# A change to a kernel

A Trainium2 kernel in Tile for eight cores. Each change is traced through the code before it is run; then its result is given, and at the end why.

## The inputs

From the reference program:

~~~python
kernel_name = 'mk_adj_resnorm_d2_adj_128_1c81bb'
~~~

The reference program's inputs, by name, type and shape, before any split over the cores:

~~~text
x: bfloat16 [2708, 128]
adj: bfloat16 [2708, 2708]
L0_gnn_msg_w: bfloat16 [128, 256]
L0_gnn_msg_b: bfloat16 [128]
L0_gnn_upd_w: bfloat16 [128, 256]
L0_gnn_upd_b: bfloat16 [128]
L0_gnn_ln_w: bfloat16 [128]
L0_gnn_ln_b: bfloat16 [128]
L1_gnn_Wq: bfloat16 [128, 128]
L1_gnn_bq: bfloat16 [128]
L1_gnn_Wk: bfloat16 [128, 128]
L1_gnn_bk: bfloat16 [128]
L1_gnn_Wv: bfloat16 [128, 128]
L1_gnn_bv: bfloat16 [128]
L1_gnn_Ws: bfloat16 [128, 128]
L1_gnn_bs: bfloat16 [128]
L1_gnn_Wb: bfloat16 [384, 1]
~~~

## The kernel

This version passes the check below. Parts that the changes do not touch are left out, as marked.

~~~python
import contextlib
import numpy as np
import ml_dtypes
import concourse.bass as bass
import concourse.tile as tile
from concourse import mybir
BF = mybir.dt.bfloat16
F32 = mybir.dt.float32
U16 = mybir.dt.uint16
I16 = mybir.dt.int16
I32 = mybir.dt.int32
U8 = mybir.dt.uint8
A = mybir.AluOpType
AX = mybir.AxisListType
ACT = mybir.ActivationFunctionType
N = 2708
D = 128
NC = 8
R = 339
P = 113
T = 3
LAST = N - R
DUP = 7 * R - LAST
COLS = NC * R
SEG = 170
NSEG = 16
K = 24
NE = 8
E = NE * 128
ECAP = 1020
LMAX = 60.0
H, C = 4, 32
def input_shard_spec():
    return {}
def kernel(tc, ins, outs):
    nc = tc.nc
# ... lines 37 to 68 left out
    with contextlib.ExitStack() as es:
        cpool = es.enter_context(tc.sbuf_pool(name="cpool", bufs=1))
# ... lines 71 to 74 left out
        def small():
            return ps_s.tile([128, 512], F32, name="ps_small")
        def big():
            return ps_b.tile([128, 512], F32, name="ps_big")
        def acc():
            return ps_a.tile([128, 512], F32, name="ps_acc")
        keyb = [cpool.tile([128, N], F32, name=f"key{t}") for t in range(2)]
        key = [keyb[t % 2][0:P] for t in range(T)]
        wide = cpool.tile([128, N], F32, name="wide")
        iotae = cpool.tile([P, E], I16, name="iotae")
        pexp = cpool.tile([128, 1], F32, name="pexp")
        CH = [(0, 4 * SEG), (4 * SEG, 8 * SEG), (8 * SEG, N)]
        def key_cols(t, c0, c1):
            lo = key[t][:].bitcast(U16).rearrange("p (c two) -> p c two", two=2)[:, :, 0]
            nc.gpsimd.iota(lo[:, c0:c1], pattern=[[1, c1 - c0]], base=c0 + (DUP if c0 >= 7 * R else 0), channel_multiplier=0)
        for c0, c1 in ((0, 4 * SEG), (4 * SEG, 8 * SEG), (8 * SEG, 7 * R), (7 * R, N)):
            key_cols(0, c0, c1)
# ... lines 92 to 95 left out
        adjb = [cpool.tile([128, N], BF, name=f"adj{t}") for t in range(T)]
        adjt = [a[0:P] for a in adjb]
        cbf = cpool.tile([128, cw], BF, name="cbf")
        xall = cpool.tile([P, NC, T, D], BF, name="xall")
        xo = cpool.tile([P, T, D], BF, name="xo")
        own = cpool.tile([P, T], F32, name="own")
        wmu = cpool.tile([128, 2, 256], BF, name="wmu")
        eidx = cpool.tile([128, NE], F32, name="eidx")
        w1 = cpool.tile([128, 5, 128], BF, name="w1")
        brow = cpool.tile([128, 7, 128], BF, name="brow")
        nc.vector.memset(brow[:], 0.0)
        bcol = cpool.tile([128, 3], BF, name="bcol")
        bc = cpool.tile([P, 5, 128], BF, name="bc")
# ... lines 109 to 141 left out
        def at(when, fn, *args):
            steps.append((when, len(steps), fn, args))
        def emit():
            for _, _, fn, args in sorted(steps, key=lambda e: e[:2]):
                fn(*args)
            steps.clear()
        V, S, G, PE = nc.vector, nc.scalar, nc.gpsimd, nc.tensor
        def lnorm_stats(src, name):
            st = wk.tile([P, nc.vector.BN_STATS_DIM], F32, name=name + "_st")
            mv = wk.tile([P, nc.vector.BN_AGGR_DIM], F32, name=name + "_mv")
            rs = wk.tile([P, 1], F32, name=name + "_rs")
            nc.vector.bn_stats(out=st[:], in_=src)
            nc.vector.bn_aggr(out=mv[:], in_=st[:])
            nc.gpsimd.tensor_scalar(out=rs[:], in0=mv[:, 1:2], scalar1=1e-5, scalar2=None, op0=A.add)
            nc.gpsimd.tensor_tensor(out=rs[:], in0=rs[:], in1=pexp[0:P], op=A.pow)
            return mv, rs
        fj = cpool.tile([P, N], BF, name="fj")
        cneg = cpool.tile([128, 2], F32, name="cneg")
        nc.vector.memset(cneg[:, 1:2], -LMAX)
        x1T = cpool.tile([128, T, 128], BF, name="x1T")
        nc.vector.memset(x1T[:, :, P:128], 0.0)
        lflag = cpool.tile([H, 1], BF, name="lflag")
        M = [cpool.tile([P, E], BF, name=f"M{t}") for t in range(T)]
        MT = [cpool.tile([128, NE, P], BF, name=f"MT{t}") for t in range(T)]
        MTa = [cpool.tile([128, NE, P], BF, name=f"MTa{t}") for t in range(T)]
        idxl = [cpool.tile([128, NE * 8], U16, name=f"idxl{t}") for t in range(T)]
        aii = [cpool.tile([P, 1], F32, name=f"aii{t}") for t in range(T)]
        dia = [cpool.tile([P, P], BF, name=f"dia{t}") for t in range(T)]
        W = 3 * K + 3
        tab = [cpool.tile([P, W], BF, name=f"tab{t}") for t in range(T)]
        rid = cpool.tile([P, 1], F32, name="rid")
# ... lines 173 to 175 left out
        cand = [cpool.tile([P, NSEG * 8], F32, name=f"cand{t}") for t in range(T)]
        deg = cpool.tile([P, T], F32, name="deg")
        ncap = cpool.tile([P, T], F32, name="ncap")
        sel = [cpool.tile([128, NE, 3], BF, name=f"sel{t}") for t in range(T)]
        selb = [cpool.tile([128, NE, W], BF, name=f"selb{t}") for t in range(T)]
        top = [cpool.tile([P, K], F32, name=f"top{t}") for t in range(T)]
        def halves(a, ty):
            return a[:].bitcast(ty).rearrange("p (k two) -> p k two", two=2)
        def key_copy(t, c0, c1, eng=S):
            (S.copy if eng is S else eng.tensor_copy)(out=halves(key[t], BF)[:, c0:c1, 1], in_=adjt[t][:, c0:c1])
        def seg_max(t, s):
            V.max(out=cand[t][:, 8 * s:8 * s + 8], in_=key[t][:, s * SEG:min(N, (s + 1) * SEG)])
        cnd = [cpool.tile([P, NSEG * 8], F32, name=f"cnd{t}") for t in range(T)]
        off = [cpool.tile([P, 2], F32, name=f"off{t}") for t in range(T)]
        dist = [cpool.tile([P, E], BF, name=f"dist{t}") for t in range(2)]
        po_t, kb_t, ohk_t, prod_t, rhs_t, pi_t, pq_t = {}, {}, {}, {}, {}, {}, {}
        def edge_chain(t, w):
            val = halves(top[t], BF)[:, :, 1]
            def c_cnd():
                V.scalar_tensor_tensor(out=cnd[t][:], in0=halves(cand[t], U16)[:, :, 0], scalar=own[:, t:t + 1], in1=cand[t][:], op0=A.not_equal, op1=A.mult)
            def c_max(k):
                V.max(out=top[t][:, 8 * k:8 * k + 8], in_=cnd[t][:])
            def c_rep(k):
                V.match_replace(out=cnd[t][:], in_to_replace=top[t][:, 8 * k:8 * k + 8], in_values=cnd[t][:], imm_value=0.0)
            def c_deg():
                vj = wk.tile([P, K], F32, name="vj")
                V.tensor_scalar(out=vj[:], in0=val, scalar1=0.0, scalar2=0.0, op0=A.is_gt, op1=A.add, accum_out=deg[:, t:t + 1])
            def c_degb():
                degb = po_t[t, 0] = wk.tile([P, 1], BF, name="degb")
                V.tensor_copy(out=degb[:], in_=deg[:, t:t + 1])
            def c_pre():
                degb = po_t[t, 0]
                po = po_t[t] = small()
                PE.matmul(po[0:P, 1:2], lhsT=cv["nsum"][0:P, 0:P], rhs=degb[:], start=True, stop=True)
                PE.matmul(po[0:P, 0:1], lhsT=cv["tri"][0:P, 0:P], rhs=degb[:], start=True, stop=True)
            def c_tab():
                b8 = top[t][:].bitcast(U8).rearrange("p (k four) -> p four k", four=4)
                G.tensor_copy(out=tab[t][:, 0:2 * K].rearrange("p (b k) -> p b k", b=2), in_=b8[:, 0:2, :])
                G.tensor_copy(out=tab[t][:, 2 * K:3 * K], in_=val)
            def c_off():
                V.tensor_copy(out=off[t][:], in_=po_t[t][0:P, 0:2])
            def c_off16():
                off16 = wk.tile([P, 1], U16, name="off16")
                V.tensor_copy(out=off16[:], in_=off[t][:, 0:1])
                V.tensor_copy(out=tab[t][:, 3 * K:3 * K + 2], in_=off16[:].bitcast(U8))
            def c_dist(h):
                S.activation(out=dist[t % 2][:, h * 512:(h + 1) * 512], in_=iotae[:, h * 512:(h + 1) * 512], func=ACT.Abs, bias=off[t][:, 1:2])
            def c_m(h):
                V.tensor_scalar(out=M[t][:, h * 512:(h + 1) * 512], in0=dist[t % 2][:, h * 512:(h + 1) * 512], scalar1=deg[:, t:t + 1], scalar2=None, op0=A.is_lt)
            def c_sel(h):
                pq = big()
                for i in range(4):
                    j = 4 * h + i
                    PE.matmul(pq[:, i * W:(i + 1) * W], lhsT=M[t][:, j * 128:(j + 1) * 128], rhs=tab[t][:], start=True, stop=True)
                S.copy(out=selb[t][:, 4 * h:4 * h + 4].rearrange("p a b -> p (a b)"), in_=pq[:, 0:4 * W])
            def c_kk():
                kk = kb_t[t, 0] = wk.tile([128, NE], F32, name="kk")
                V.scalar_tensor_tensor(out=kk[:], in0=selb[t][:, :, 3 * K + 1], scalar=-256.0, in1=eidx[:], op0=A.mult, op1=A.add)
            def c_kb():
                kb = kb_t[t] = wk.tile([128, NE], BF, name="kb")
                V.tensor_tensor(out=kb[:], in0=kb_t[t, 0][:], in1=selb[t][:, :, 3 * K], op=A.subtract)
            def c_ohk():
                ohk = ohk_t[t] = wk.tile([128, NE, K], BF, name="ohk")
                V.tensor_tensor(out=ohk[:], in0=cv["iotak"].unsqueeze(1).to_broadcast([128, NE, K]),
                                in1=kb_t[t][:].unsqueeze(2).to_broadcast([128, NE, K]), op=A.is_equal)
            def c_prod(b0, b1):
                if b0 == 0:
                    prod_t[t] = wk.tile([128, NE, 3, K], BF, name="prod")
                V.tensor_tensor(out=prod_t[t][:, :, b0:b1], in0=selb[t][:, :, b0 * K:b1 * K].rearrange("p i (b k) -> p i b k", b=b1 - b0),
                                in1=ohk_t[t][:].unsqueeze(2).to_broadcast([128, NE, b1 - b0, K]), op=A.mult)
            def c_sum(b0, b1):
                with nc.allow_low_precision("one nonzero term a sum"):
                    V.tensor_reduce(out=sel[t][:, :, b0:b1], in_=prod_t[t][:, :, b0:b1], axis=AX.X, op=A.add)
            def c_rhs():
                rhs2 = rhs_t[t] = wk.tile([128, 2, NE, 8], BF, name="rhs2")
                V.tensor_tensor(out=rhs2[:], in0=sel[t][:, :, 0:2].rearrange("p i b -> p b i").unsqueeze(3).to_broadcast([128, 2, NE, 8]),
                                in1=cv["maskg2"].rearrange("p (b g) -> p b g", b=2).unsqueeze(2).to_broadcast([128, 2, NE, 8]), op=A.mult)
            def c_idx():
                pi = small()
                for b in range(2):
                    PE.matmul(pi[:, 0:NE * 8], lhsT=cv["r16"], rhs=rhs_t[t][:, b].rearrange("p a b -> p (a b)"), start=(b == 0), stop=(b == 1))
                V.tensor_copy(out=idxl[t][:], in_=pi[:, 0:NE * 8])
# ... lines 258 to 282 left out
            at(w[2] + (2.4, 2.35, 2.4)[t], c_idx)
            at(w[2] + 2.7, lambda: G.indirect_copy(G0[t][:, 0:ECAP], dT[:], idxl[t][:], True))
        def mt_build(t, h):
            pt = big()[:].bitcast(BF)
            for i in range(4):
                PE.transpose(pt[:, i * 114:i * 114 + P], M[t][:, (4 * h + i) * 128:(4 * h + i + 1) * 128], ident[0:P, 0:P])
            S.copy(out=MT[t][:, 4 * h:4 * h + 4], in_=pt[:, 0:4 * 114].rearrange("k (s p) -> k s p", s=4)[:, :, 0:P])
        def mta_build(t, eng, h0, h1):
            eng.tensor_tensor(out=MTa[t][:, h0:h1], in0=MT[t][:, h0:h1], in1=sel[t][:, h0:h1, 2].unsqueeze(2).to_broadcast([128, h1 - h0, P]), op=A.mult)
        def diagonal(t):
            cdj = wk.tile([P, NSEG * 8], F32, name="cdj")
            V.scalar_tensor_tensor(out=cdj[:], in0=halves(cand[t], U16)[:, :, 0], scalar=own[:, t:t + 1], in1=halves(cand[t], BF)[:, :, 1],
                                   op0=A.is_equal, op1=A.mult, accum_out=aii[t][:])
            S.mul(out=dia[t][:], in_=ident[0:P, 0:P], mul=aii[t][:])
        NG = 4 * T
        NF = NG + 3 * T
        fl = cpool.tile([P, NF + 2 * T], F32, name="fl")
        flb = cpool.tile([P, NF + 2 * T], BF, name="flb")
        fs = cpool.tile([1, 2], F32, name="fs")
        def negatives(t, i):
            n = N // 4
            V.tensor_scalar(out=fj[:, i * n:(i + 1) * n], in0=adjt[t][:, i * n:(i + 1) * n], scalar1=0.0, scalar2=0.0, op0=A.min, op1=A.add,
                            accum_out=fl[:, 4 * t + i:4 * t + i + 1])
        def row_flags(t):
            cval = halves(cand[t], BF)[:, :, 1]
            o = NG + 3 * t
            S.activation(out=fj[:, 0:NSEG], in_=cval[:, 7::8], func=ACT.Sign, accum_out=fl[:, o:o + 1])
            S.activation(out=fj[:, 0:NSEG * 8], in_=cval, func=ACT.Sign, accum_out=fl[:, o + 1:o + 2])
            S.activation(out=fl[:, o + 2:o + 3], in_=off[t][:, 1:2], func=ACT.Relu, scale=-1.0, bias=ncap[:, t:t + 1])
            S.activation(out=fl[:, NF + t:NF + t + 1], in_=aii[t][:], func=ACT.Sign)
        def edge_caps():
            G.tensor_scalar(out=ncap[:], in0=deg[:], scalar1=-2.0 * ECAP, scalar2=None, op0=A.add)
        def core_flag():
            S.copy(out=fl[:, NF + T:NF + 2 * T], in_=deg[:])
            S.activation(out=flb[:, 0:NG], in_=fl[:, 0:NG], func=ACT.Sign, scale=-1.0)
            S.copy(out=flb[:, NG:NF + 2 * T], in_=fl[:, NG:NF + 2 * T])
            pf = small()
            PE.matmul(pf[0:1, 0:NF + 2 * T], lhsT=trii1[0:P], rhs=flb[:], start=True, stop=True)
            S.activation(out=fj[0:1, 0:2 * T], in_=pf[0:1, NF:NF + 2 * T], func=ACT.Copy, scale=-1.0, accum_out=fs[:, 0:1])
            S.activation(out=fj[0:1, 0:NF], in_=pf[0:1, 0:NF], func=ACT.Copy, accum_out=fs[:, 1:2])
            S.activation(out=yo[0:1, T * D:T * D + 1], in_=fs[:, 1:2], func=ACT.Sign, bias=fs[:, 0:1])
        G0 = [cpool.tile([128, E], BF, name=f"G0_{t}") for t in range(T)]
        for t in range(T):
            nc.vector.memset(G0[t][:, ECAP:E], 0.0)
        aggT = cpool.tile([128, T, 128], BF, name="aggT")
        nc.vector.memset(aggT[:, :, P:128], 0.0)
        x1 = cpool.tile([P, T, D], BF, name="x1")
        xb = cpool.tile([P, T, D], F32, name="xb")
        dT = cpool.tile([128, COLS], BF, name="dT")
        wT = cpool.tile([128, 4, 128], BF, name="wT")
        xoT = cpool.tile([128, T, 128], BF, name="xoT")
        nc.vector.memset(xoT[:, :, P:128], 0.0)
        s_sb = cpool.tile([P, T, D], BF, name="s_sb")
        gd = cpool.tile([P, T, D], BF, name="gd")
        def weights(w):
            pw = small()[:].bitcast(BF)
            for i in range(2):
                PE.transpose(pw[:, i * 128:(i + 1) * 128], wmu[:, w, i * 128:(i + 1) * 128], ident)
            S.copy(out=wT[:, 2 * w:2 * w + 2].rearrange("p a b -> p (a b)"), in_=pw[:, 0:256])
        def own_xT():
            px = small()[:].bitcast(BF)
            for t in range(T):
                PE.transpose(px[:, t * 114:t * 114 + P], xo[:, t, :], ident[0:P, 0:P])
            S.copy(out=xoT[:, :, 0:P], in_=px[:, 0:342].rearrange("k (t p) -> k t p", t=T)[:, :, 0:P])
        def own_s():
            psx = small()
            for t in range(T):
                o = psx[:, t * D:(t + 1) * D]
                PE.matmul(o, lhsT=xoT[:, t], rhs=wT[:, 0], start=True, stop=False)
                PE.matmul(o, lhsT=cv["row0"], rhs=brow[:, 0], start=False, stop=True)
            S.copy(out=s_sb[:].rearrange("p t d -> p (t d)"), in_=psx[0:P, 0:T * D])
        def own_d_msg():
            psd = small()
            for t in range(T):
                o = psd[:, t * D:(t + 1) * D]
                PE.matmul(o, lhsT=ident[0:P, :], rhs=s_sb[:, t], start=True, stop=False)
                PE.matmul(o, lhsT=xoT[:, t], rhs=wT[:, 1], start=False, stop=True)
            S.activation(out=gd[:].rearrange("p t d -> p (t d)"), in_=psd[0:P, 0:T * D], func=ACT.Gelu)
        xt_t = {}
        def d_xT(s):
            pt = big()[:].bitcast(BF)
            xt = xt_t[s] = wk.tile([128, 2 * T, P], BF, name="xt")
            for i in range(2 * T):
                PE.transpose(pt[:, i * 114:i * 114 + P], xall[:, s + i // T, i % T, :], ident[0:P, 0:P])
            S.copy(out=xt[:], in_=pt[:, 0:6 * 114].rearrange("k (s p) -> k s p", s=2 * T)[:, :, 0:P])
        def d_rows(s, h):
            pd = big()
            PE.matmul(pd[:, 0:R], lhsT=wT[:, 1], rhs=xt_t[s][:, h * T:(h + 1) * T], start=True, stop=True)
            S.copy(out=dT[:, (s + h) * R:(s + h + 1) * R].rearrange("k (p t) -> k t p", t=T),
                   in_=pd[:, 0:R].rearrange("k (t p) -> k t p", t=T))
        def w_prep():
            G.tensor_copy(out=w1[:, 2].rearrange("k (c h) -> k c h", h=H), in_=w1[:, 4].rearrange("k (h c) -> k c h", h=H))
            G.tensor_copy(out=brow[0:1, 4].rearrange("k (c h) -> k c h", h=H), in_=brow[0:1, 6].rearrange("k (h c) -> k c h", h=H))
        def x_bias():
            for t in range(T):
                G.tensor_tensor(out=xb[:, t], in0=xo[:, t], in1=bc[:, 1], op=A.add)
        pa_t, pm_t = {}, {}
        pp_t = {}
        def l0_pre(t, h):
            pm = pp_t[t, h] = acc() if (t, h) == (T - 1, 0) else big()
            for i in range(4):
                j = 4 * h + i
                PE.matmul(pm[:, i * D:(i + 1) * D], lhsT=M[t][:, j * 128:(j + 1) * 128], rhs=s_sb[:, t], start=(i == 0), stop=False)
        def l0_msg(t, h):
            msg = pm_t[t, h] = wk.tile([128, 4, D], BF, name=f"msg{h}")
            if (t, h) not in pp_t:
                l0_pre(t, h)
            pm = pp_t[t, h]
            for i in range(4):
                j = 4 * h + i
                PE.matmul(pm[:, i * D:(i + 1) * D], lhsT=G0[t][:, j * 128:(j + 1) * 128], rhs=ident, start=False, stop=(i == 3))
            S.activation(out=msg[:].rearrange("p a b -> p (a b)"), in_=pm[:], func=ACT.Gelu)
        def l0_agg(t, h):
            if h == 0:
                pa_t[t] = acc()
            for i in range(4):
                PE.matmul(pa_t[t][:, 0:P], lhsT=pm_t[t, h][:, i], rhs=MTa[t][:, 4 * h + i], start=(h == 0 and i == 0), stop=False)
            if h == 1:
                PE.matmul(pa_t[t][:, 0:P], lhsT=gd[:, t], rhs=dia[t][:], start=False, stop=True)
                S.copy(out=aggT[:, t, 0:P], in_=pa_t[t][:, 0:P])
        h_t = [cpool.tile([P, D], F32, name=f"h{t}") for t in range(T)]
        st_t = {}
        def u_gelu(t):
            pu = small()
            o = pu[:, 0:D]
            PE.matmul(o, lhsT=xoT[:, t], rhs=wT[:, 2], start=True, stop=False)
            PE.matmul(o, lhsT=cv["row0"], rhs=brow[:, 1], start=False, stop=False)
            PE.matmul(o, lhsT=aggT[:, t], rhs=wT[:, 3], start=False, stop=True)
            S.activation(out=h_t[t][:], in_=pu[0:P, 0:D], func=ACT.Gelu)
        def u_add(t):
            V.tensor_tensor(out=h_t[t][:], in0=h_t[t][:], in1=xo[:, t], op=A.add)
        def u_stats(t, n):
            st = st_t[t, n] = wk.tile([P, V.BN_STATS_DIM], F32, name=f"st{n}")
            V.bn_stats(out=st[:], in_=h_t[t][:])
        def u_aggr(t, n):
            mv = st_t[t, n, "mv"] = wk.tile([P, V.BN_AGGR_DIM], F32, name=f"mv{n}")
            V.bn_aggr(out=mv[:], in_=st_t[t, n][:])
        def u_rstd(t, n):
            rs = st_t[t, n, "rs"] = wk.tile([P, 1], F32, name=f"rs{n}")
            (V if t == T - 1 else G).tensor_scalar(out=rs[:], in0=st_t[t, n, "mv"][:, 1:2], scalar1=1e-5, scalar2=None, op0=A.add)
            G.tensor_tensor(out=rs[:], in0=rs[:], in1=pexp[0:P], op=A.pow)
        def u_ln1a(t):
            V.scalar_tensor_tensor(out=h_t[t][:], in0=h_t[t][:], scalar=st_t[t, 0, "mv"][:, 0:1], in1=bc[:, 0], op0=A.subtract, op1=A.mult)
        def u_ln1b(t):
            V.scalar_tensor_tensor(out=h_t[t][:], in0=h_t[t][:], scalar=st_t[t, 0, "rs"][:], in1=xb[:, t], op0=A.mult, op1=A.add)
        def u_ln2(t):
            V.tensor_scalar(out=x1[:, t], in0=h_t[t][:], scalar1=st_t[t, 1, "mv"][:, 0:1], scalar2=st_t[t, 1, "rs"][:], op0=A.subtract, op1=A.mult)
        def u_out(t):
            pt = small()[:].bitcast(BF)
            PE.transpose(pt[:, 0:P], x1[:, t], ident[0:P, 0:P])
            V.tensor_copy(out=x1T[:, t, 0:P], in_=pt[:, 0:P])
        def layer0(t, m0, m1, a0, a1, g, u, r1, r2):
            at(m0, l0_msg, t, 0)
            at(m1, l0_msg, t, 1)
            at(a0, l0_agg, t, 0)
            at(a1, l0_agg, t, 1)
            at(g, u_gelu, t)
            if u is None:
                at(r1, u_rstd, t, 0)
                at(r2, u_rstd, t, 1)
                return
            for when, fn_, a in ((u, u_add, ()), (u + .3, u_stats, (0,)), (u + .65, u_aggr, (0,)), (r1, u_rstd, (0,)), (u + .75, u_ln1a, ()),
                                 (r1 + .8, u_ln1b, ()), (r1 + 1.2, u_stats, (1,)), (r1 + 1.5, u_aggr, (1,)), (r2, u_rstd, (1,)), (r2 + .8, u_ln2, ()), (r2 + 1.2, u_out, ())):
                at(when, fn_, t, *a)
        xg = cpool.tile([128, T, NC, P], BF, name="xg")
        q = cpool.tile([P, T, D], BF, name="q")
        kvo = cpool.tile([P, T, 2 * D], BF, name="kvo")
        lii = cpool.tile([P, T, H], F32, name="lii")
        pvd = cpool.tile([P, T, D + H], BF, name="pvd")
        zb = cpool.tile([P, T], F32, name="zb")
        xrh = cpool.tile([P, T, D], F32, name="xrh")
        xs = cpool.tile([P, T, D], F32, name="xs")
        wa = cpool.tile([P, D], F32, name="wa")
        wb = cpool.tile([P, D], F32, name="wb")
        bcf = cpool.tile([128, 2], F32, name="bcf")
        kv = cpool.tile([128, COLS], F32, name="kv")
        kvb = kv[:].bitcast(BF).rearrange("k (s p t two) -> k s p t two", s=NC, t=T, two=2)
        yo = cpool.tile([P, T * D + 1], BF, name="yo")
        V.memset(yo[:, T * D:T * D + 1], 0.0)
        G1 = [cpool.tile([128, E], F32, name=f"G1_{t}") for t in range(T)]
        for t in range(T):
            nc.vector.memset(G1[t][:, ECAP:E], 0.0)
        nb = cpool.tile([128, 4], BF, name="nb")
        nn = cpool.tile([H, 4], F32, name="nn")
        ex = cpool.tile([H, 4], F32, name="ex")
        V.memset(ex[:, 0:2], 0.125)
        V.memset(ex[:, 2:4], 0.5)
        lab = [cpool.tile([128, D], F32, name=f"lab{i}") for i in range(2)]
        labb = [cpool.tile([128, D], BF, name=f"labb{i}") for i in range(2)]
        lna = cpool.tile([128, 2], F32, name="lna")
        def lb_gram():
            pw = small()
            for i in range(2):
                PE.matmul(pw[:, i * D:(i + 1) * D], lhsT=w1[:, i], rhs=w1[:, i], start=True, stop=True)
            for i in range(2):
                S.copy(out=lab[i][:], in_=pw[:, i * D:(i + 1) * D])
        def lb_mask():
            blk = headsel.unsqueeze(2).to_broadcast([128, H, C])
            for i in range(2):
                G.tensor_tensor(out=labb[i][:].rearrange("p (h c) -> p h c", h=H), in0=lab[i][:].rearrange("p (h c) -> p h c", h=H), in1=blk, op=A.mult)
                b = bcol[:, 2 - 2 * i:3 - 2 * i]
                G.tensor_tensor(out=nb[:, 2 + i:3 + i], in0=b, in1=b, op=A.mult)
        def lb_square():
            pw = small()
            for i in range(2):
                PE.matmul(pw[:, i * D:(i + 1) * D], lhsT=labb[i][:], rhs=labb[i][:], start=True, stop=True)
            for i in range(2):
                S.activation(out=lab[i][:], in_=pw[:, i * D:(i + 1) * D], func=ACT.Square, accum_out=lna[:, i:i + 1])
            S.copy(out=nb[:, 0:2], in_=lna[:])
        def lb_norm():
            pw = small()
            PE.matmul(pw[0:H, 0:4], lhsT=headsel, rhs=nb[:], start=True, stop=True)
            S.copy(out=nn[:], in_=pw[0:H, 0:4])
        def lb_bound():
            G.tensor_tensor(out=nn[:], in0=nn[:], in1=ex[:], op=A.pow)
            G.tensor_scalar(out=nn[:, 0:2], in0=nn[:, 0:2], scalar1=float(np.sqrt(D)), scalar2=None, op0=A.mult)
            G.tensor_tensor(out=nn[:, 0:2], in0=nn[:, 0:2], in1=nn[:, 2:4], op=A.add)
            G.tensor_tensor(out=nn[:, 0:1], in0=nn[:, 0:1], in1=nn[:, 1:2], op=A.mult)
        def lb_flag():
            S.activation(out=nn[:, 1:2], in_=nn[:, 0:1], func=ACT.Relu, bias=cneg[0:H, 1:2], scale=float(1.1 / np.sqrt(C)))
            S.activation(out=lflag[:], in_=nn[:, 1:2], func=ACT.Sign)
        ff = cpool.tile([1, 2], F32, name="ff")
        fi = cpool.tile([1, 1], I32, name="fi")
        def flag_count():
            pf = small()
            PE.matmul(pf[0:1, 0:NC], lhsT=trii1[0:P], rhs=yg12[:, :, 2 * D], start=True, stop=True)
            PE.matmul(pf[0:1, NC:NC + 1], lhsT=trii1[0:H], rhs=lflag[:], start=True, stop=True)
            S.activation(out=fj[0:1, 0:NC + 1], in_=pf[0:1, 0:NC + 1], func=ACT.Copy, accum_out=ff[:, 0:1])
            G.tensor_copy(out=fi[:], in_=ff[:, 0:1])
        def dense_path():
            sp = cpool
            blk = sp.tile([128, C, H], F32, name="sl_blk")
            nc.vector.tensor_copy(out=blk[:], in_=headsel.unsqueeze(1).to_broadcast([128, C, H]))
            mean = sp.tile([128, 128], F32, name="sl_mean")
            nc.vector.memset(mean[:], 1.0 / D)
            cols = sp.tile([128, 8], BF, name="sl_cols")
            for i, n in enumerate(["L0_gnn_msg_b", "L0_gnn_upd_b", "L0_gnn_ln_w", "L0_gnn_ln_b", "L1_gnn_bq", "L1_gnn_bk", "L1_gnn_bv", "L1_gnn_bs"]):
                nc.sync.dma_start(out=cols[:, i:i + 1], in_=ins[n][:].unsqueeze(1))
            wbc = sp.tile([128, 3], BF, name="sl_wbc")
            nc.sync.dma_start(out=wbc[:], in_=ins["L1_gnn_Wb"][:, :].rearrange("(a k) o -> k (a o)", a=3))
            cf = sp.tile([128, 8], F32, name="sl_cf")
            nc.vector.tensor_copy(out=cf[:], in_=cols[:])
            gw = sp.tile([128, 2], F32, name="sl_gw")
            nc.vector.tensor_tensor(out=gw[:, 0:1], in0=wbc[:, 0:1], in1=wbc[:, 2:3], op=A.add)
            nc.vector.tensor_tensor(out=gw[:, 1:2], in0=wbc[:, 1:2], in1=wbc[:, 2:3], op=A.subtract)
            x1t, ab, dn = adjb
            kT, vT = keyb[0][:].bitcast(BF)[:, 0:N], keyb[0][:].bitcast(BF)[:, N:2 * N]
            big_a, big_b = keyb[1], wide
            xc = sp.tile([128, 1], BF, name="sl_xc")
            cs = sp.tile([128, 16], F32, name="sl_cs")
            cb = sp.tile([128, 2], BF, name="sl_cb")
            qb = sp.tile([128, 128], BF, name="sl_qb")
            V = nc.vector
            nc.vector.tensor_copy(out=dn[:, 0:7 * R], in_=dT[:, 0:7 * R])
            nc.vector.tensor_copy(out=dn[:, 7 * R:N], in_=dT[:, 7 * R + DUP:COLS])
            def col_norm(dst, src, tmp):
                pn = small()
                nc.tensor.matmul(pn[:, 0:1], lhsT=mean[:], rhs=src, start=True, stop=True)
                V.tensor_tensor(out=tmp[:, 0:1], in0=src, in1=pn[:, 0:1], op=A.subtract)
                V.tensor_tensor(out=tmp[:, 1:2], in0=tmp[:, 0:1], in1=tmp[:, 0:1], op=A.mult)
                nc.tensor.matmul(pn[:, 1:2], lhsT=mean[:], rhs=tmp[:, 1:2], start=True, stop=True)
                V.tensor_scalar(out=tmp[:, 1:2], in0=pn[:, 1:2], scalar1=1e-5, scalar2=None, op0=A.add)
                nc.gpsimd.tensor_tensor(out=tmp[:, 1:2], in0=tmp[:, 1:2], in1=pexp[:], op=A.pow)
                V.tensor_tensor(out=dst, in0=tmp[:, 0:1], in1=tmp[:, 1:2], op=A.mult)
            with tc.For_i(0, N, 1) as i:
# ... lines 548 to 551 left out
                V.tensor_tensor(out=cs[:, 0:1], in0=pu[:, 0:1], in1=cf[:, 0:1], op=A.add)
                nc.scalar.activation(out=big_a[:], in_=dn[:], func=ACT.Gelu, bias=cs[:, 0:1])
                V.scalar_tensor_tensor(out=big_b[:], in0=big_a[:], scalar=1.0, in1=ab[:], op0=A.mult, op1=A.mult, accum_out=cs[:, 1:2])
                V.tensor_copy(out=cb[:, 0:1], in_=cs[:, 1:2])
                nc.tensor.matmul(pu[:, 1:2], lhsT=wT[:, 2], rhs=xc[:], start=True, stop=False)
                nc.tensor.matmul(pu[:, 1:2], lhsT=wT[:, 3], rhs=cb[:, 0:1], start=False, stop=True)
                nc.scalar.activation(out=cs[:, 2:3], in_=pu[:, 1:2], func=ACT.Gelu, bias=cf[:, 1:2])
                V.tensor_tensor(out=cs[:, 2:3], in0=cs[:, 2:3], in1=xc[:], op=A.add)
                col_norm(cs[:, 3:4], cs[:, 2:3], cs[:, 4:6])
# ... lines 561 to 563 left out
            for c0 in range(0, N, 512):
                c1 = min(N, c0 + 512)
                for j, (dst, w) in enumerate(((kT, w1[:, 1]), (vT, w1[:, 2]))):
                    pk = big()
                    nc.tensor.matmul(pk[:, 0:c1 - c0], lhsT=w, rhs=x1t[:, c0:c1], start=True, stop=True)
                    V.tensor_scalar(out=dst[:, c0:c1], in0=pk[:, 0:c1 - c0], scalar1=bcf[:, j:j + 1], scalar2=None, op0=A.add)
            with tc.For_i(0, N, 1) as i:
# ... lines 571 to 581 left out
                    pk = big()
                    nc.tensor.matmul(pk[:, 0:c1 - c0], lhsT=qb[:], rhs=kT[:, c0:c1], start=True, stop=True)
                    V.tensor_tensor(out=big_a[:, c0:c1], in0=pk[:, 0:c1 - c0], in1=big_b[:, c0:c1], op=A.add)
                V.tensor_reduce(out=cs[:, 2:3], in_=big_a[:], axis=AX.X, op=A.max)
                V.tensor_scalar(out=big_a[:], in0=big_a[:], scalar1=cs[:, 2:3], scalar2=None, op0=A.subtract)
                nc.scalar.activation(out=big_a[:], in_=big_a[:], func=ACT.Exp)
                V.scalar_tensor_tensor(out=big_b[:], in0=ab[:], scalar=0.0, in1=big_a[:], op0=A.not_equal, op1=A.mult, accum_out=cs[:, 3:4])
                V.scalar_tensor_tensor(out=big_a[:], in0=big_b[:], scalar=1.0, in1=vT[:], op0=A.mult, op1=A.mult, accum_out=cs[:, 4:5])
                V.tensor_scalar(out=cs[:, 3:4], in0=cs[:, 3:4], scalar1=1e-30, scalar2=None, op0=A.max)
                V.reciprocal(out=cs[:, 3:4], in_=cs[:, 3:4])
                V.tensor_tensor(out=cs[:, 4:5], in0=cs[:, 4:5], in1=cs[:, 3:4], op=A.mult)
                V.tensor_tensor(out=cs[:, 5:6], in0=cs[:, 4:5], in1=gw[:, 0:1], op=A.mult)
                V.scalar_tensor_tensor(out=cs[:, 5:6], in0=cs[:, 1:2], scalar=gw[:, 1:2], in1=cs[:, 5:6], op0=A.mult, op1=A.add)
                nc.tensor.matmul(pu[:, 2:3], lhsT=mean[:], rhs=cs[:, 5:6], start=True, stop=True)
                nc.scalar.activation(out=cs[:, 7:8], in_=pu[:, 2:3], func=ACT.Tanh, scale=0.5 * D)
                V.tensor_scalar(out=cs[:, 7:8], in0=cs[:, 7:8], scalar1=0.5, scalar2=0.5, op0=A.mult, op1=A.add)
                V.tensor_tensor(out=cs[:, 8:9], in0=cs[:, 1:2], in1=cs[:, 4:5], op=A.subtract)
                V.tensor_scalar(out=cs[:, 8:9], in0=cs[:, 8:9], scalar1=cs[:, 7:8], scalar2=cs[:, 4:5], op0=A.mult, op1=A.add)
                V.tensor_tensor(out=cs[:, 8:9], in0=cs[:, 8:9], in1=xc[:], op=A.add)
                col_norm(cb[:, 1:2], cs[:, 8:9], cs[:, 9:11])
                nc.sync.dma_start(out=out[bass.ds(i, 1), :].rearrange("o c -> c o"), in_=cb[:, 1:2])
        def own_proj(t):
            pq = small()
            PE.matmul(pq[:], lhsT=cv["row0"], rhs=brow[:, 2:6], start=True, stop=False)
            PE.matmul(pq[:], lhsT=x1T[:, t], rhs=w1[:, 0:4], start=False, stop=True)
            S.mul(out=q[:, t], in_=pq[0:P, 0:D], mul=float(1.0 / np.sqrt(np.float32(C))))
            S.copy(out=kvo[:, t], in_=pq[0:P, D:3 * D])
            S.mul(out=xrh[:, t], in_=pq[0:P, 3 * D:4 * D], mul=0.5)
        def own_xs(t, eng):
            eng.tensor_tensor(out=xs[:, t], in0=xrh[:, t], in1=x1[:, t], op=A.add)
        pd_t = [cpool.tile([P, 1], F32, name=f"pd{t}") for t in range(T)]
        def own_mask(t):
            G.tensor_scalar(out=pd_t[t][:], in0=aii[t][:], scalar1=0.0, scalar2=-1e4, op0=A.is_equal, op1=A.mult)
        def own_logit(t):
            lj = wk.tile([P, D], F32, name="lj")
            V.tensor_tensor(out=lj[:], in0=q[:, t], in1=kvo[:, t, 0:D], op=A.mult)
            V.tensor_reduce(out=lii[:, t], in_=lj[:].rearrange("p (h c) -> p h c", h=H), axis=AX.X, op=A.add)
        def own_exp(t):
            S.activation(out=pvd[:, t, D:D + H], in_=lii[:, t], func=ACT.Exp, bias=pd_t[t][:])
        def own_pv(t):
            V.tensor_tensor(out=pvd[:, t, 0:D].rearrange("p (c h) -> p c h", h=H), in0=kvo[:, t, D:2 * D].rearrange("p (c h) -> p c h", h=H),
                            in1=pvd[:, t, D:D + H].unsqueeze(1).to_broadcast([P, C, H]), op=A.mult)
            zj = wk.tile([P, D], F32, name="zj")
            V.scalar_tensor_tensor(out=zj[:], in0=xrh[:, t], scalar=1.0, in1=wb[:], op0=A.mult, op1=A.mult, accum_out=zb[:, t:t + 1])
        def warm(n):
            pw = acc()
            for i in range(n):
                PE.matmul(pw[:], lhsT=ident, rhs=w1[:, 0:4], start=True, stop=True)
        def kv_table(t, h, split):
            s = slice(h * 4, (h + 1) * 4)
            for j, w in enumerate((w1[:, 1], w1[:, 2])):
                pk = acc() if t == T - 1 and h and j else big()
                if (0, 0) < (t, h) < (T - 1, 0):
                    warm(1)
                PE.matmul(pk[:, 0:452], lhsT=w, rhs=xg[:, t, s], start=True, stop=True)
                o, i = kvb[:, s, :, t, j], pk[:, 0:452].rearrange("k (s p) -> k s p", s=4)
                if split and j:
                    V.tensor_scalar(out=o, in0=i, scalar1=bcf[:, j:j + 1], scalar2=None, op0=A.add)
                else:
                    S.activation(out=o, in_=i, func=ACT.Identity, bias=bcf[:, j:j + 1])
        def layer1_gather(t):
            G.indirect_copy(G1[t][:, 0:ECAP], kv[:], idxl[t][:], True)
        qe = [cpool.tile([128, E], BF, name=f"qe{t}") for t in range(T)]
        pr_t = [cpool.tile([128, E], BF, name=f"pr{t}") for t in range(2)]
        pvp_t = [cpool.tile([128, NE, D + H], BF, name=f"pvp{t}") for t in range(2)]
        pv_t, pl_t, o_t = {}, {}, {}
        den_t = [cpool.tile([P, H], F32, name=f"den{t}") for t in range(T)]
        ot_t = [cpool.tile([P, D], F32, name=f"ot{t}") for t in range(T)]
        df_t = [cpool.tile([P, D], F32, name=f"df{t}") for t in range(T)]
        o2_t = [cpool.tile([P, D], F32, name=f"o2{t}") for t in range(T)]
        z_t = cpool.tile([P, T], F32, name="z_t")
        def a_q(t, h):
            pq = big()
            PE.matmul(pq[:], lhsT=q[:, t], rhs=M[t][:, h * 512:(h + 1) * 512], start=True, stop=True)
            S.copy(out=qe[t][:, h * 512:(h + 1) * 512], in_=pq[:])
        def gcol(t):
            return G1[t][:].bitcast(BF).rearrange("p (c two) -> p c two", two=2)
        def a_prod(t, h):
            r = slice(h * 512, (h + 1) * 512)
            V.tensor_tensor(out=pr_t[t % 2][:, r], in0=qe[t][:, r], in1=gcol(t)[:, r, 0], op=A.mult)
        def a_v(t, h):
            pv = pv_t[t, h] = big()[:].bitcast(BF)
            for i in range(4):
                PE.transpose(pv[:, i * D:(i + 1) * D], gcol(t)[:, (4 * h + i) * 128:(4 * h + i + 1) * 128, 1], ident)
        def a_logit(t, h):
            pl = small()
            for i in range(4):
                j = 4 * h + i
                PE.matmul(pl[:, i * H:(i + 1) * H], lhsT=pr_t[t % 2][:, j * 128:(j + 1) * 128], rhs=headsel, start=True, stop=True)
            S.activation(out=pvp_t[t % 2][:, 4 * h:4 * h + 4, D:D + H], in_=pl[:, 0:4 * H].rearrange("p (a b) -> p a b", b=H), func=ACT.Exp)
        def a_pv(t, h):
            g = slice(4 * h, 4 * h + 4)
            pvp = pvp_t[t % 2]
            V.tensor_tensor(out=pvp[:, g, 0:D].rearrange("p a (c h) -> p a c h", h=H), in0=pv_t[t, h][:, 0:4 * D].rearrange("p (a c h) -> p a c h", a=4, h=H),
                            in1=pvp[:, g, D:D + H].unsqueeze(2).to_broadcast([128, 4, C, H]), op=A.mult)
        def a_own(t):
            po = o_t[t] = acc()
            PE.matmul(po[0:P, 0:D + H], lhsT=ident[0:P, 0:P], rhs=pvd[:, t], start=True, stop=False)
        def a_out(t, h):
            for i in range(4):
                j = 4 * h + i
                PE.matmul(o_t[t][0:P, 0:D + H], lhsT=MT[t][:, j], rhs=pvp_t[t % 2][:, j], start=False, stop=(j == NE - 1))
        def a_den(t):
            V.tensor_scalar(out=den_t[t][:], in0=o_t[t][0:P, D:D + H], scalar1=1e-30, scalar2=2.0, op0=A.max, op1=A.mult)
        def a_rec(t):
            V.reciprocal(out=den_t[t][:], in_=den_t[t][:])
        def a_div(t):
            V.tensor_tensor(out=ot_t[t][:].rearrange("p (c h) -> p c h", h=H), in0=o_t[t][0:P, 0:D].rearrange("p (c h) -> p c h", h=H),
                            in1=den_t[t][:].unsqueeze(1).to_broadcast([P, C, H]), op=A.mult)
        def a_gate(t):
            zj = wk.tile([P, D], F32, name="zj")
            V.scalar_tensor_tensor(out=zj[:], in0=ot_t[t][:], scalar=1.0, in1=wa[:], op0=A.mult, op1=A.mult, accum_out=z_t[:, t:t + 1])
            S.activation(out=z_t[:, t:t + 1], in_=z_t[:, t:t + 1], func=ACT.Tanh, bias=zb[:, t:t + 1])
        def a_diff(t, eng):
            eng.tensor_tensor(out=df_t[t][:], in0=xrh[:, t], in1=ot_t[t][:], op=A.subtract)
        def a_sum(t, eng):
            eng.tensor_tensor(out=o2_t[t][:], in0=xs[:, t], in1=ot_t[t][:], op=A.add)
        def a_mix(t):
            V.scalar_tensor_tensor(out=df_t[t][:], in0=df_t[t][:], scalar=z_t[:, t:t + 1], in1=o2_t[t][:], op0=A.mult, op1=A.add)
        def a_stats(t):
            st = st_t[t, 2] = wk.tile([P, V.BN_STATS_DIM], F32, name="st2")
            V.bn_stats(out=st[:], in_=df_t[t][:])
        def a_ln(t):
            (V if t == T - 1 else G).tensor_scalar(out=yo[:, t * D:(t + 1) * D], in0=df_t[t][:], scalar1=st_t[t, 2, "mv"][:, 0:1], scalar2=st_t[t, 2, "rs"][:], op0=A.subtract, op1=A.mult)
        def gates():
            G.tensor_tensor(out=wa[:], in0=bc[:, 2], in1=bc[:, 4], op=A.add)
            G.tensor_tensor(out=wb[:], in0=bc[:, 3], in1=bc[:, 4], op=A.subtract)
            G.tensor_copy(out=bcf[:], in_=bcol[:, 0:2])
        z = 54.2
        e = z + 11.75
        dum = cpool.tile([1, 1], F32, name="dum")
        V.memset(dum[:], 0.0)
        at(11.0, lambda: S.activation(out=dum[:], in_=dum[:], func=ACT.Gelu))
        at(14.1, weights, 0)
        at(14.2, weights, 1)
        for i, w in enumerate((11.1, 11.2, 11.3)):
            at(w, key_copy, 0, *CH[i])
        at(13.9, key_copy, 1, 0, 8 * SEG, S)
        at(17.5, key_copy, 1, 8 * SEG, N, G)
        at(20.5, key_copy, 2, 0, 8 * SEG, G)
        at(22.1, key_copy, 2, 8 * SEG, N, G)
        for s in range(NSEG):
            at(12.5 + .25 * s, seg_max, 0, s)
            at(17.6 + .46 * s, seg_max, 1, s)
            at(25.8 + .35 * s, seg_max, 2, s)
        edge_chain(0, (17.5, 21.1, 23.8))
        edge_chain(1, (25.9, 29.4, 32.2))
        edge_chain(2, (32.0, 34.8, 37.2))
        for w, fn_, a in ((16.8, d_xT, (0,)), (17.4, d_xT, (2,)), (18.0, d_rows, (0, 0)), (18.3, d_rows, (0, 1)), (22.97, d_xT, (4,)),
                          (22.95, d_rows, (2, 0)), (22.96, d_rows, (2, 1)), (22.98, d_xT, (6,)), (23.0, d_rows, (4, 0)), (23.1, d_rows, (4, 1)),
                          (23.7, d_rows, (6, 0)), (24.0, d_rows, (6, 1)), (26.25, own_xT, ()), (26.9, own_s, ()), (28.0, own_d_msg, ()),
                          (23.7, w_prep, ()), (28.5, x_bias, ()), (28.6, gates, ()),
                          (32.5, lb_gram, ()), (33.8, lb_mask, ()), (42.0, lb_square, ()), (45.6, lb_norm, ()), (51.2, lb_bound, ()), (z + 9.5, lb_flag, ())):
            at(w, fn_, *a)
        at(32.0, diagonal, 0)
        at(30.3, mt_build, 0, 0)
        at(30.35, mt_build, 0, 1)
        at(31.6, mta_build, 0, G, 0, NE)
        layer0(0, 32.7, 33.6, 34.3, 35.1, 35.8, None, 39.0, 44.4)
        for w, fn_, a in ((36.3, u_add, (0,)), (36.4, u_stats, (0, 0)), (36.5, u_aggr, (0, 0)), (39.9, u_ln1a, (0,)),
                          (40.2, u_ln1b, (0,)), (40.4, u_stats, (0, 1)), (40.6, u_aggr, (0, 1)), (45.1, u_ln2, (0,)), (46.7, u_out, (0,))):
            at(w, fn_, *a)
        at(40.3, diagonal, 1)
        at(33.6, mt_build, 1, 0)
        at(33.7, mt_build, 1, 1)
        at(39.75, mta_build, 1, V, 0, 4)
        at(39.8, mta_build, 1, V, 4, NE)
        layer0(1, 39.8, 40.0, 41.0, 41.3, 41.8, None, 44.5, 46.15)
        for w, fn_, a in ((42.8, u_add, (1,)), (43.0, u_stats, (1, 0)), (43.2, u_aggr, (1, 0)), (43.3, u_ln1a, (1,)),
                          (45.6, u_ln1b, (1,)), (45.7, u_stats, (1, 1)), (46.1, u_aggr, (1, 1)), (47.55, u_ln2, (1,)), (47.6, u_out, (1,))):
            at(w, fn_, *a)
        at(40.7, diagonal, 2)
        at(38.9, l0_pre, 2, 0)
        at(38.95, l0_pre, 2, 1)
        at(38.5, mt_build, 2, 0)
        at(38.6, mt_build, 2, 1)
        at(40.9, mta_build, 2, V, 0, 4)
        at(41.0, mta_build, 2, V, 4, NE)
        layer0(2, 44.4, 44.8, 45.8, 46.5, 47.1, 47.2, 47.9, 49.45)
        for i, w in enumerate((41.1, 41.15, 41.2, z + 6.47, 48.4, 49.5, 50.9, 50.92, 50.94, 50.96, z + 1.45, z + 6.45)):
            at(w, negatives, i // 4, i % 4)
        yg0 = cpool.tile([P, NC, D], BF, name="yg0")
        yg12 = cpool.tile([P, NC, 2 * D + 1], BF, name="yg12")
        with tc.manual_schedule(), contextlib.ExitStack() as ces:
            cc = None
            def open_cc(*shared):
                nonlocal cc
                ces.close()
                cc = ces.enter_context(tc.collective(replica_groups=[list(range(NC))], shared_outs=list(shared), sems=T))
            def send(t):
                cc.remote_dma_broadcast_einops(xg[:, t], x1T[:, t, 0:P], remote_sem=cc.sems[t], repeat="R k p -> S k R p")
            def recv(t):
                cc.wait_inc(cc.sems[t], 16, acquire=[xg[:, t]])
            def dest(t):
                return yg12[:, :, (t - 1) * D:t * D + (t == T - 1)] if t else yg0[:]
            def send_out(t):
                cc.remote_dma_broadcast_einops(dest(t), yo[:, t * D:(t + 1) * D + (t == T - 1)], remote_sem=cc.sems[t], repeat="R p c -> S p R c")
            def store(*ts):
                for t in ts:
                    cc.wait_inc(cc.sems[t], 16, acquire=[dest(t)])
                y, t0, n = (yg12 if ts[0] else yg0), ts[0], len(ts)
                nc.sync.dma_start(out=out[0:7 * R, :].rearrange("(s p t) c -> p s t c", s=7, t=T)[:, :, t0:t0 + n], in_=y[:, 0:7, 0:n * D].rearrange("p s (t c) -> p s t c", c=D))
                last = out[LAST:N, :].rearrange("(p t) c -> p t c", t=T)
                p0 = [-(-(DUP - t) // T) for t in ts]
                for i, t in enumerate(ts):
                    if p0[i] < max(p0):
                        nc.sync.dma_start(out=last[p0[i]:max(p0), t], in_=y[p0[i]:max(p0), 7, i * D:(i + 1) * D])
                nc.sync.dma_start(out=last[max(p0):P, t0:t0 + n], in_=y[max(p0):P, 7, 0:n * D].rearrange("p (t c) -> p t c", c=D))
            at(45.6, open_cc, xg[:])
            at(46.8, send, 0)
            at(47.85, send, 1)
            at(51.1, send, 2)
            at(47.88, recv, 0)
            at(48.7, recv, 1)
            at(52.5, recv, 2)
            for h in range(2):
                at(47.9 + .1 * h, kv_table, 0, h, False)
                at((48.8, 50.7)[h], kv_table, 1, h, False)
                at(52.6 + .1 * h, kv_table, 2, h, True)
            at(51.0, own_proj, 0)
            at(47.2, warm, 6)
            at(47.65, warm, 2)
            at(51.1, warm, 1)
            at(z + .02, own_proj, 1)
            at(z + .3, own_proj, 2)
            at(47.4, lambda: S.activation(out=dum[:], in_=dum[:], func=ACT.Exp))
            for t in range(T):
                at(46.3, own_mask, t)
                at(z + (.12, .4, 1.4)[t], own_xs, t, V)
                at((52.9, z + .15, z + 1.12)[t], own_logit, t)
                at(z + (.25, .8, 1.5)[t], own_exp, t)
                at(z + (.35, 1.1, 1.6)[t], own_pv, t)
                at(z + 3.9 * t - .2, layer1_gather, t)
                for h in range(2):
                    at(z + (.1, 1.2, 2.)[t] + .1 * h, a_q, t, h)
                at(z + (3.2, 5.6, 9.4)[t], row_flags, t)
            at(46.4, edge_caps)
            at(e + 1.9, core_flag)
            at(e - .1, lambda: open_cc(yg0[:], yg12[:]))
            for w, fn_, t, *a in (
                    (z + 4.1, a_prod, 0, 0), (z + 4.1, a_v, 0, 0), (z + 4.7, a_prod, 0, 1), (z + 4.7, a_logit, 0, 0), (z + 4.75, a_v, 0, 1), (z + 5.3, a_logit, 0, 1),
                    (z + 5.4, a_own, 0), (z + 6.0, a_pv, 0, 0), (z + 6.2, a_out, 0, 0), (z + 6.4, a_pv, 0, 1), (z + 6.6, a_out, 0, 1), (z + 7.6, a_den, 0), (z + 7.7, a_rec, 0),
                    (z + 7.75, a_div, 0), (z + 7.8, a_gate, 0),
                    (z + 7.9, a_v, 1, 0), (z + 7.95, a_prod, 1, 0), (z + 8.0, a_logit, 1, 0), (z + 8.05, a_v, 1, 1), (z + 8.5, a_prod, 1, 1), (z + 8.6, a_logit, 1, 1),
                    (z + 9.1, a_own, 1), (z + 9.1, a_pv, 1, 0), (z + 9.2, a_out, 1, 0), (z + 9.3, a_diff, 0, V), (z + 9.4, a_sum, 0, V),
                    (z + 9.5, a_pv, 1, 1), (z + 9.6, a_out, 1, 1), (z + 9.9, a_mix, 0), (z + 10.2, a_stats, 0), (z + 10.5, u_aggr, 0, 2), (z + 10.55, a_den, 1), (z + 10.7, a_rec, 1),
                    (z + 10.8, a_div, 1), (z + 11.0, a_gate, 1), (e + .15, a_diff, 1, G), (e + .2, a_sum, 1, G),
                    (e, a_v, 2, 0), (e, a_prod, 2, 0), (e + .1, u_rstd, 0, 2), (e + .4, a_logit, 2, 0), (e + .45, a_v, 2, 1), (e + 1.7, a_mix, 1), (e + .6, a_prod, 2, 1), (e + 1.1, a_logit, 2, 1),
                    (e + 2.0, a_stats, 1), (e + 1.25, a_own, 2), (e + 2.1, u_aggr, 1, 2), (e + 1.3, a_pv, 2, 0), (e + 1.4, a_out, 2, 0), (e + 2.15, u_rstd, 1, 2), (e + 1.45, a_ln, 0),
                    (e + 1.65, a_pv, 2, 1), (e + 1.7, a_out, 2, 1), (e + 1.9, send_out, 0), (e + 2.2, a_ln, 1), (e + 2.4, send_out, 1),
                    (e + 2.9, a_den, 2), (e + 3.0, a_rec, 2), (e + 3.1, a_div, 2), (e + 3.3, a_gate, 2),
                    (e + 3.5, a_diff, 2, V), (e + 3.7, a_sum, 2, V), (e + 4.1, a_mix, 2), (e + 4.5, a_stats, 2), (e + 4.8, u_aggr, 2, 2), (e + 5.0, u_rstd, 2, 2), (e + 5.8, a_ln, 2), (e + 6.0, send_out, 2)):
                at(w, fn_, t, *a)
            at(e + 4.5, store, 0)
            at(e + 7.5, store, 1, 2)
            at(e + 8., flag_count)
            emit()
        fv = nc.values_load(fi[0:1, 0:1], min_val=0, max_val=NC + H)
        with tc.If(fv > 0):
            dense_path()
~~~

## The check

Each version is built for the chip and then run in the instruction-level simulator with its race detector on. The run must end, and the outputs must be finite and agree with the reference within bounds. A version can fail by a data race, a semaphore race, a deadlock, NaN or inf, wrong values, a read of memory that it has not written, or a refusal by the build. The simulator fills memory that was never written with NaN and refuses most reads of bytes that still belong to an earlier tile. Tile gives a tile its slot at its first write; tiles of one tag take their slots in the order in which the code first writes them, while other ready work may be reordered; a deadlock over slots is found when the kernel is built.

## Change 1, to the kernel above

~~~diff
--- before.py
+++ after.py
@@ -701,8 +701,14 @@
         def a_stats(t):
             st = st_t[t, 2] = wk.tile([P, V.BN_STATS_DIM], F32, name="st2")
             V.bn_stats(out=st[:], in_=df_t[t][:])
+        nm_t = [cpool.tile([P, 1], F32, name=f"nm{t}") for t in range(T - 1)]
+        def a_nm(t):
+            G.tensor_scalar(out=nm_t[t][:], in0=st_t[t, 2, "mv"][:, 0:1], scalar1=st_t[t, 2, "rs"][:], scalar2=-1.0, op0=A.mult, op1=A.mult)
         def a_ln(t):
-            (V if t == T - 1 else G).tensor_scalar(out=yo[:, t * D:(t + 1) * D], in0=df_t[t][:], scalar1=st_t[t, 2, "mv"][:, 0:1], scalar2=st_t[t, 2, "rs"][:], op0=A.subtract, op1=A.mult)
+            if t < T - 1:
+                S.activation(out=yo[:, t * D:(t + 1) * D], in_=df_t[t][:], func=ACT.Identity, bias=nm_t[t][:], scale=st_t[t, 2, "rs"][:])
+                return
+            V.tensor_scalar(out=yo[:, t * D:(t + 1) * D], in0=df_t[t][:], scalar1=st_t[t, 2, "mv"][:, 0:1], scalar2=st_t[t, 2, "rs"][:], op0=A.subtract, op1=A.mult)
         def gates():
             G.tensor_tensor(out=wa[:], in0=bc[:, 2], in1=bc[:, 4], op=A.add)
             G.tensor_tensor(out=wb[:], in0=bc[:, 3], in1=bc[:, 4], op=A.subtract)
@@ -758,7 +764,7 @@
         at(40.9, mta_build, 2, V, 0, 4)
         at(41.0, mta_build, 2, V, 4, NE)
         layer0(2, 44.4, 44.8, 45.8, 46.5, 47.1, 47.2, 47.9, 49.45)
-        for i, w in enumerate((41.1, 41.15, 41.2, z + 6.47, 48.4, 49.5, 50.9, 50.92, 50.94, 50.96, z + 1.45, z + 6.45)):
+        for i, w in enumerate((41.1, 41.15, 41.2, 47.56, 48.4, 49.5, 50.9, 50.92, 50.94, 50.96, 50.97, z + 6.45)):
             at(w, negatives, i // 4, i % 4)
         yg0 = cpool.tile([P, NC, D], BF, name="yg0")
         yg12 = cpool.tile([P, NC, 2 * D + 1], BF, name="yg12")
@@ -776,8 +782,8 @@
                 return yg12[:, :, (t - 1) * D:t * D + (t == T - 1)] if t else yg0[:]
             def send_out(t):
                 cc.remote_dma_broadcast_einops(dest(t), yo[:, t * D:(t + 1) * D + (t == T - 1)], remote_sem=cc.sems[t], repeat="R p c -> S p R c")
-            def store(*ts):
-                for t in ts:
+            def store(*ts, after=()):
+                for t in ts + after:
                     cc.wait_inc(cc.sems[t], 16, acquire=[dest(t)])
                 y, t0, n = (yg12 if ts[0] else yg0), ts[0], len(ts)
                 nc.sync.dma_start(out=out[0:7 * R, :].rearrange("(s p t) c -> p s t c", s=7, t=T)[:, :, t0:t0 + n], in_=y[:, 0:7, 0:n * D].rearrange("p s (t c) -> p s t c", c=D))
@@ -823,16 +829,16 @@
                     (z + 5.4, a_own, 0), (z + 6.0, a_pv, 0, 0), (z + 6.2, a_out, 0, 0), (z + 6.4, a_pv, 0, 1), (z + 6.6, a_out, 0, 1), (z + 7.6, a_den, 0), (z + 7.7, a_rec, 0),
                     (z + 7.75, a_div, 0), (z + 7.8, a_gate, 0),
                     (z + 7.9, a_v, 1, 0), (z + 7.95, a_prod, 1, 0), (z + 8.0, a_logit, 1, 0), (z + 8.05, a_v, 1, 1), (z + 8.5, a_prod, 1, 1), (z + 8.6, a_logit, 1, 1),
-                    (z + 9.1, a_own, 1), (z + 9.1, a_pv, 1, 0), (z + 9.2, a_out, 1, 0), (z + 9.3, a_diff, 0, V), (z + 9.4, a_sum, 0, V),
-                    (z + 9.5, a_pv, 1, 1), (z + 9.6, a_out, 1, 1), (z + 9.9, a_mix, 0), (z + 10.2, a_stats, 0), (z + 10.5, u_aggr, 0, 2), (z + 10.55, a_den, 1), (z + 10.7, a_rec, 1),
+                    (z + 9.1, a_own, 1), (z + 9.1, a_pv, 1, 0), (z + 9.2, a_out, 1, 0), (e + .01, a_diff, 0, G), (e + .02, a_sum, 0, G),
+                    (z + 9.5, a_pv, 1, 1), (z + 9.6, a_out, 1, 1), (e + 1.5, a_mix, 0), (e + 1.75, a_stats, 0), (e + 1.8, u_aggr, 0, 2), (z + 10.55, a_den, 1), (z + 10.7, a_rec, 1),
                     (z + 10.8, a_div, 1), (z + 11.0, a_gate, 1), (e + .15, a_diff, 1, G), (e + .2, a_sum, 1, G),
-                    (e, a_v, 2, 0), (e, a_prod, 2, 0), (e + .1, u_rstd, 0, 2), (e + .4, a_logit, 2, 0), (e + .45, a_v, 2, 1), (e + 1.7, a_mix, 1), (e + .6, a_prod, 2, 1), (e + 1.1, a_logit, 2, 1),
-                    (e + 2.0, a_stats, 1), (e + 1.25, a_own, 2), (e + 2.1, u_aggr, 1, 2), (e + 1.3, a_pv, 2, 0), (e + 1.4, a_out, 2, 0), (e + 2.15, u_rstd, 1, 2), (e + 1.45, a_ln, 0),
-                    (e + 1.65, a_pv, 2, 1), (e + 1.7, a_out, 2, 1), (e + 1.9, send_out, 0), (e + 2.2, a_ln, 1), (e + 2.4, send_out, 1),
+                    (e, a_v, 2, 0), (e, a_prod, 2, 0), (e + 2.1, u_rstd, 0, 2), (e + 2.12, a_nm, 0), (e + .4, a_logit, 2, 0), (e + .45, a_v, 2, 1), (e + 1.7, a_mix, 1), (e + .6, a_prod, 2, 1), (e + 1.1, a_logit, 2, 1),
+                    (e + 2.0, a_stats, 1), (e + 1.25, a_own, 2), (e + 2.1, u_aggr, 1, 2), (e + 1.3, a_pv, 2, 0), (e + 1.4, a_out, 2, 0), (e + 2.4, u_rstd, 1, 2), (e + 2.2, a_ln, 0),
+                    (e + 1.65, a_pv, 2, 1), (e + 1.7, a_out, 2, 1), (e + 2.3, send_out, 0), (e + 2.5, a_nm, 1), (e + 3.35, a_ln, 1), (e + 3.4, send_out, 1),
                     (e + 2.9, a_den, 2), (e + 3.0, a_rec, 2), (e + 3.1, a_div, 2), (e + 3.3, a_gate, 2),
                     (e + 3.5, a_diff, 2, V), (e + 3.7, a_sum, 2, V), (e + 4.1, a_mix, 2), (e + 4.5, a_stats, 2), (e + 4.8, u_aggr, 2, 2), (e + 5.0, u_rstd, 2, 2), (e + 5.8, a_ln, 2), (e + 6.0, send_out, 2)):
                 at(w, fn_, t, *a)
-            at(e + 4.5, store, 0)
+            at(e + 4.5, lambda: store(0, after=(1,)))
             at(e + 7.5, store, 1, 2)
             at(e + 8., flag_count)
             emit()
~~~

### Trace

1. The hunks in diff order.
 - Hunk 1 adds `nm_t`, two `[P, 1]` F32 tiles in `cpool`, and `a_nm` on G. `a_ln` for t = 0, 1 becomes an S activation; t = 2 stays on V.
 - Hunk 2 moves `negatives(0, 3)` from z + 6.47 to 47.56 and `negatives(2, 2)` from z + 1.45 to 50.97. Both write `fj` and a column of `fl`.
 - Hunk 3 gives `store` an `after` tuple, so its wait loop runs over `ts + after`, on `cc.sems[t]` with `dest(t)` acquired.
 - Hunk 4 moves diff, sum, mix, stats, aggr, rstd, ln and send of tile 0. It moves rstd, ln and send of tile 1, and inserts the two `a_nm` calls. Pool tags `st2`, `mv2`, `rs2` are touched.
 - Hunk 4 also calls `store(0, after=(1,))` at e + 4.5. `store(1, 2)` stays at e + 7.5.

2. Hunk 1, arithmetic and operands. `a_nm` gives (mean × rs) × −1. The activation gives rs × x + nm, which is (x − mean) × rs, as before. `nm_t`, `df_t` and `rs2` lie in SBUF over partitions 0 to 112, so G touches no PSUM. The Trainium skill's ScalarE page allows scale and bias as per-partition pointer operands, and both here are `[P, 1]` F32. The list has T − 1 = 2 entries and is indexed only with t = 0, 1. The output goes to BF16 in `yo`, as before. Growth is 8 bytes a partition before padding.

3. Is every value written before its first read for tile 0? The emit order is diff e + .01, sum e + .02, mix e + 1.5, stats e + 1.75, aggr e + 1.8, rstd e + 2.1, nm e + 2.12, ln e + 2.2, send e + 2.3. The gate at z + 7.8 writes `z_t[:, 0]` before the mix. `xs[:, 0]` was made at z + .12 and `ot_t[0]` at z + 7.75. Each step's source is traced earlier, and the cross-engine hops G to V to G to S are tracked tile accesses.

4. The same for tile 1: mix e + 1.7, stats e + 2.0, aggr e + 2.1, rstd e + 2.4, nm e + 2.5, ln e + 3.35, send e + 3.4. Tile 2 keeps aggr e + 4.8, rstd e + 5.0, ln e + 5.8, send e + 6.0. `core_flag` at e + 1.9 still writes the last column of `yo`, which only `send_out(2)` carries. All orders hold.

5. Do the longer lives of `mv2` or `rs2` create a slot cycle? `u_aggr(1, 2)` at e + 2.1 first writes a second `mv2` while `a_nm(0)` at e + 2.12 still has to read the first, so two are live. The bufs count of `wk` is left out. However, `d_xT(0)` at 16.8 and `d_xT(2)` at 17.4 both write tag `xt` before `d_rows(0, 0)` at 18.0 reads the first. The unchanged kernel therefore already holds two tiles of one `wk` tag live in trace order. For `rs2`, `rstd(1)` at e + 2.4 comes after the last reader, `a_ln(0)` at e + 2.2. The third `mv2` at e + 4.8 comes after both earlier ones are read. Even a one-slot `mv2` would have V wait for a G instruction that does not depend on that V instruction. The printed lines give no cycle here.

6. Hunk 2. `negatives` reads `adjt[t]`, already consumed by `key_copy` by about 22, and writes its own column, 3 or 10, of `fl`. `core_flag` reads `fl` at e + 1.9. `fj` is scratch shared by V and S; its overlapping writes are tracked. Moving both calls earlier leaves all twelve ahead of `core_flag`.

7. Hunks 3 and 4: how often is each semaphore waited on? In the old code, for the second collective, `store(0)` does `wait_inc(cc.sems[0], 16, ...)` once, and `store(1, 2)` does `sems[1]` and `sems[2]` once each. In the first collective `recv(0)`, `recv(1)`, `recv(2)` also wait once each. So each semaphore has one wait of 16 per collective.

8. What raises them? `send_out(t)` issues one broadcast per core with `remote_sem=cc.sems[t]`. With eight cores, each receives eight writes, and one round meets the wait of 16. `send_out(1)` occurs once, at e + 3.4, so `sems[1]` of the collective opened at e − .1 gains one round of 16. `flag_count` and `dense_path`'s printed lines raise nothing on it.

9. New sequence: `store(0, after=(1,))` has `ts + after` = (0, 1). It waits for 16 on `sems[0]` and then 16 on `sems[1]`, acquiring `yg0` and `yg12[:, :, 0:128]`. Those 16 arrive. Then `store(1, 2)` runs `wait_inc(cc.sems[1], 16, acquire=[dest(1)])` again. Is that second wait met by the same round? The call names an increment, not a level as `wait_ge` does. Read that way, the second call asks for a further 16, a total of 32, or for 16 after the first were consumed. The only round is 16, so it never arrives.

10. Could the second call be harmless? Only if `wait_inc` tests an absolute level of 16. Its body is not printed and the Trainium skill does not say. No line in `store` skips an already received tile, and no `open_cc` comes between e + 4.5 and e + 7.5 to give fresh semaphores.

11. Could the first store itself block the sends? `send_out(2)` at e + 6.0 is traced after the wait at e + 4.5. That wait needs every core's `send_out(1)` at e + 3.4, which is earlier on every core and does not need `send_out(2)`. No cross-core cycle arises there.

12. Weighing. The arithmetic, the slots and the moved reads all close. The one unmatched count is `sems[1]`: two waits of 16 against one round of 16. The wait in `store(1, 2)` would then stall for ever, with the output rows of tiles 1 and 2 unwritten. Whether found at build or in the simulator, the forecast is a hang. The remaining doubt is the level reading of `wait_inc`, under which the change would pass.

Verdict before the run: it deadlocks (chance of passing: 27 in 100).

### Result

The version deadlocked.

~~~text
concourse.bass_interp.DeadlockException: Deadlock detected!
 Core 5 deadlocked waiting for Sem105 (collective_4_88), sem=16 is_ge 32 in instruction I-2421
 Core 5 deadlocked waiting for Sem97 (barrier_Pool_Activation_PE_DVE_SP_release), sem=0 is_ge 1 in instruction I-2357
 Core 3 deadlocked wait
~~~

## Trying a fix

Step 9 found it: Core 5's Sem105 (collective_4_88), likely the second collective's `cc.sems[1]`, stands at 16, one round, against 32, two declarations. Its barrier_Pool_Activation_PE_DVE_SP_release line (0 of 1) is likely a consequence; the Core 3 line is cut. Each tile needs one declaration.

~~~diff
--- before.py
+++ after.py
@@ -783,6 +783,10 @@
             def send_out(t):
                 cc.remote_dma_broadcast_einops(dest(t), yo[:, t * D:(t + 1) * D + (t == T - 1)], remote_sem=cc.sems[t], repeat="R p c -> S p R c")
+            landed = set()
             def store(*ts, after=()):
                 for t in ts + after:
+                    if t in landed:
+                        continue
+                    landed.add(t)
                     cc.wait_inc(cc.sems[t], 16, acquire=[dest(t)])
                 y, t0, n = (yg12 if ts[0] else yg0), ts[0], len(ts)
~~~

`store(0, after=(1,))` declares tiles 0 and 1, and `store(1, 2)` declares only tile 2, so each semaphore expects 16 and receives 16. The earlier acquire of `dest(1)` still guards the later reads of `yg12`. No memory or send is added. The build had already accepted the slots. The remaining risk is a race or a wrong value in the moved tile 0 and tile 1 tail that the deadlock hid, which the printed order does not suggest. Chance of passing: 93 in 100.

The patched version passed the check.

The run confirms that one announcement per tile ends the deadlock and that no second fault lay behind it in the simulator; the patched version was not run on a chip. The patch cures the fault and gives up no part of the change. `after=(1,)` still does not hold the DMAs of `store(0, after=(1,))`, which read only `yg0`. No other printed line announces a slot twice. The moved calls were tested only together.

## Why change 1 failed

`cc.wait_inc` tests no level: each call announces a further count, and later accesses to the acquired buffers wait for the running total. The rule comes from the tools' settled behaviour. Before the change, `recv` and `store` announced each slot once per collective, matching its one round of sends.

A chip would hang too: by the code's arithmetic, nothing ever adds the missing 16. Not run on a chip.

The trace in hindsight. The forecast was right, by the right cause. Steps 8 and 9 decided it. Step 10 left `wait_inc` open as a guess; the result settles that it counts increments. Step 9 is false in "It waits for 16 on `sems[0]`", and step 12 in "The wait in `store(1, 2)` would then stall for ever": the call executes nothing and holds no engine. What waits includes this core's later accesses to the acquired buffers, here among them the DMAs that read `yg12`, and the end of the kernel, where every announced count is waited for. Step 11 is right that `send_out(2)` is traced later, but it treats the call at e + 4.5 as a wait that could block, and "That wait needs every core's `send_out(1)`" is false: the DMAs of `store(0, after=(1,))` read only `yg0`, whose acquire is on `sems[0]`. Step 11's conclusion, no cross-core cycle there, still stands. Step 5 could not see the left-out bufs count of `wk`; the patched version keeps that schedule and passed, so the doubt closes for the simulator.

To carry over. When a change adds a `wait_inc` on a slot that another call already announces within the same collective, add up all announced counts and compare them with what the sends deliver.
